# Transformer block: relative-position attention and gated expert feed-forward

A Trainium2 kernel in raw Bass, and a series of changes to it. Each change is traced through the code, then its result is given.

Each engine runs its own program in one `nc.Block()`, and all order between engines comes from semaphores. The head loop is a software pipeline of 16 slots per iteration: iteration h runs first score units for head h + 1, second units for head h lagging by `LAG` slots, and position terms for heads h + 3 and h + 4. The position terms go from PSUM banks 6 and 7 through ACT, DVE and Pool into `dq_e` and `ajp`, then by SP DMAs to the DRAM buffers `dq_d` and `aj_d`, and come back sheared, for instance into `WTb` by `load_windows`. PE keeps part of its heads in a hardware loop, where each trip subtracts from its semaphores what two heads add. The expert layers run at head `hm`, between the two parts of the head loop, and `combine` and the projections fill later iterations.

## The inputs

The reference program's inputs, by name, type and shape:

~~~text
L0_attn_x: float32 [4, 1024, 128]
L0_attn_w_qkv: float32 [384, 128]
L0_attn_w_proj: float32 [128, 128]
L0_attn_b_proj: float32 [128]
L0_attn_rpe_q_table: float32 [16, 8, 63]
L0_attn_rpe_k_table: float32 [16, 8, 63]
L0_attn_rpe_v_table: float32 [16, 63, 8]
L0_ffn_gate_w: float32 [64, 128]
L0_ffn_gate_b: float32 [64]
L0_ffn_w1: float32 [64, 88, 128]
L0_ffn_w2: float32 [64, 128, 88]
L0_ffn_w3: float32 [64, 88, 128]
L0_ffn_ws1: float32 [176, 128]
L0_ffn_ws2: float32 [128, 176]
L0_ffn_ws3: float32 [176, 128]
~~~

## The kernel

This version passes the check below. Parts that the changes do not touch are left out, as marked.

~~~python
from contextlib import ExitStack
import concourse.bass as bass
from concourse import mybir
F32 = mybir.dt.float32
BF16 = mybir.dt.bfloat16
I32 = mybir.dt.int32
ALU = mybir.AluOpType
ACT = mybir.ActivationFunctionType
AX = mybir.AxisListType
P = 128
COMBOS = 6
K_PART = [0, 0, 1, 1, 0, 2]
Q_PART = [0, 1, 0, 1, 2, 0]
TILE = 32
WIN = 3 * TILE
SPAN = 6 * TILE
REACH = SPAN + P - 1
VARS = 2
DIST = 4 * TILE - 1
ROW_M = 8
ROW_S = 11
ROW_L = 65
ROW_K = 73
ROWS = 71
IMAGE = ROWS - ROW_S
LOW = DIST - 1
DROW = 1024 + 128
SLOTS = 16
LAG = 6
PAIR = 2
CHUNKS = 4
PITCH = 1024 + TILE
BIG = 1.0e30
def wait(eng, sem, value):
    if not isinstance(value, int) or value > 0:
        eng.wait_ge(sem, value)
def span(lo, hi, half):
    lo, hi = max(lo, 512 * half), min(hi, 512 * half + 512)
    return (lo, hi) if lo < hi else None
def value_variant(r):
    return 1 if r <= -2 else 0
# ... lines 42 to 48 left out
def program(nc, x, wqkvg, w_proj, b_proj, rk_far, rq_far, rk_dist, rq_dist, rv_rows, rv_far,
            gate_b, w13, w2, ws1, ws3, ws2, ident_c, tri_c, kconst_c, vmask_c, slot_c, out):
    B, N, C = x.shape
    T = B * N
    NB = T // P
    G = T // 512
    H = 16
    HD = C // H
    HEADS = B * H
    NJ = N // P
    E = gate_b.shape[1]
    I = w13.shape[3]
    QUADS = E // 4
    assert (T // 512) % 2 == 0 and QUADS % 2 == 0
    SC = float(HD) ** -0.5
    CAP = 64
    hm = 30
    LISTS = 25
    ctx = ExitStack()
    with ctx:
        def sb(name, shape, dt=F32):
            return ctx.enter_context(nc.sbuf_tensor(name, shape, dt))
        def sem(name):
            return ctx.enter_context(nc.semaphore(name))
        def dram(name, shape, dt=F32):
            return nc.dram_tensor(name, shape, dt, kind="Internal").ap()
# ... lines 75 to 83 left out
        X = sb("X", [P, NB, C])
        XNA = sb("XNA", [P, NB, C])
        VR = sb("VR", [P, B, NJ, H, HD])
        TV = sb("TV", [P, H, VARS, HD])
        PT = sb("PT", [P, TILE + NJ * N + TILE])
# ... lines 89 to 98 left out
        WT = sb("WT", [P, PAIR, 2 * N])
# ... lines 100 to 104 left out
        WP = sb("WP", [P, NJ, SPAN])
        TOE = sb("TOE", [P, SPAN, HD])
# ... lines 107 to 122 left out
        KT = sb("KT", [P, CAP + T // 8])
# ... lines 124 to 129 left out
        LG = LGt[:, :].rearrange("p (a e) -> p a e", e=E)
# ... lines 131 to 142 left out
        QB = NB // 4
# ... lines 144 to 149 left out
        KR, CR = WPf[:, 0:512], WPf[:, 512:N]
        QP0, fz = cut(PT, fz, [P, 3, 512], BF16)
        QP = [QP0]
        KP = [cut(TOEf, 0, [P, 3, 512], BF16)[0]]
        CP = [cut(TOEf, 768, [P, 3, 512], BF16)[0]]
# ... lines 155 to 167 left out
        CT = WTf[:, 2 * N:3 * N].rearrange("p (a n) -> p a n", a=2)
# ... lines 169 to 208 left out
        SETS = len(W13)
        assert 8 * I == 704
        XBT = [TOEf[:, 256 * p:256 * p + 256] for p in range(2)]
        EH = [TOEf[0:I, 512 + 256 * p:768 + 256 * p] for p in range(2)]
        EG = [dq_e[0:I, 256 * p:256 * p + 256] for p in range(2)]
        EY = [dq_s[:, 512 * p:512 * p + 256].rearrange("p (a n) -> p a n", n=P) for p in range(2)]
        Y = XNA
        PS = ctx.enter_context(nc.psum_tensor("PS", [P, 8, 512], F32))
        MISC = PS[:, 6:8, :].rearrange("p a b -> p (a b)")
# ... lines 218 to 239 left out
        rows_out, y_in, acc_added, acc_in = sem("rows_out"), [sem(f"y_in{n}") for n in range(4)], sem("acc_added"), sem("acc_in")
        rows1_in, rows2_in, qd_in, ka_in = sem("rows1_in"), sem("rows2_in"), sem("qd_in"), sem("ka_in")
        wt_in = [sem(f"wt_in{q}") for q in range(CHUNKS)]
        s1_ready, s1_read, s2_ready, s2_read = (
            sem("s1_ready"), sem("s1_read"), sem("s2_ready"), sem("s2_read"))
        top_ready, top_psum, top_read, mparts_ready, mrow_in = (
            sem("top_ready"), sem("top_psum"), sem("top_read"), sem("mparts_ready"), sem("mrow_in"))
        dq_psum, dq_copied, dq_out, dq_in = sem("dq_psum"), sem("dq_copied"), sem("dq_out"), sem("dq_in")
        aj_psum, aj_high, aj_copied, aj_mid, aj_parts, aj_out = (
            sem("aj_psum"), sem("aj_high"), sem("aj_copied"), sem("aj_mid"), sem("aj_parts"), sem("aj_out"))
        win_in, toe_in, toe_out = [sem("win_in0"), sem("win_in1")], sem("toe_in"), sem("toe_out")
        y_psum, ym_ready = sem("y_psum"), sem("ym_ready")
# ... lines 252 to 263 left out
        def live(h, c):
            return c is None or 0 <= h < HEADS
        def iterations(eng, body):
            for h in range(-4, hm):
                body(0, h, True)
            yield
            for h in range(hm, HEADS + 2):
                body(0, h, True)
        def routing(h):
            q, j = divmod(h + 3, 7)
            return (q, j) if 0 <= q < 4 else (None, None)
        def fresh(h):
            return h % 2 == 0 or h == hm - 1
        def after(g, count, n=1):
            return not isinstance(g, int) or g + n < count
        def projected(h, s):
            early = G // 2
            return {(HEADS, 10): range(0, early // 2), (HEADS + 1, 0): range(early // 2, early),
                    (None, None): range(early, G)}.get((h, s), ())
        def load_w13(eng, e):
            k = e % SETS
            eng.dma_start(W13[k].rearrange("p (j a) w i -> p j (a w i)", j=2),
                          w13.rearrange("p (j m) w i -> p j m (w i)", j=2)[:, :, 2 * e:2 * e + 2, :].rearrange("p j a n -> p j (a n)")
                          ).then_inc(w13_in[k], 16)
        def load_w2(eng, e):
            k = e % SETS
            eng.dma_start(W2[k][0:I, :, :].rearrange("p (j a) c -> p j (a c)", j=2),
                          w2.rearrange("i (j m) c -> i j m c", j=2)[:, :, 2 * e:2 * e + 2, :].rearrange("i j a c -> i j (a c)")
                          ).then_inc(w2_in[k], 16)
        def place(h):
            pair, r = divmod(h, 2 * H)
            return 2 * pair + r % 2, r // 2
        def rows(t, offset, pattern):
            return bass.AP(t.tensor, offset, pattern)
        ROWS_IN = 16 * 2
        TABLES = 16 * 3
        WINDOWS = 16
        AJ_OUT = 16 * 4
        STORES = 16 * (2 * COMBOS + 4)
        ZEROS = 16 * (4 + 5)
        ACC_ZEROS = 16 * ((T + P) // (2 * (C + E)))
        ROWS_OUT = 16 * (G + 4)
        block = ctx.enter_context(nc.Block())
        @block.sync
        def _(sp):
            def parts_out(dst, src, part, sem_):
# ... lines 310 to 315 left out
            def rows_out_of(img, tok, src, part, sem_):
                for n in range(COMBOS):
                    sp.dma_start(img[:, 0:COMBOS * HD, tok].rearrange("h (d n) t -> h d n t", n=COMBOS)[:, :, n, :],
                                 src[:, part[n], :]).then_inc(sem_, 16)
# ... lines 320 to 329 left out
            sp.dma_start(rvr_s, rv_rows.rearrange("m h d -> m (h d)")).then_inc(w_in, 16)
            sp.dma_start(rev_s, rows(ident_c, 3, [[1, P], [1, P]])).then_inc(w_in, 16)
            sp.dma_start(bp_s, b_proj.partition_broadcast(P)).then_inc(w_in, 16)
            sp.dma_start(gb_s, gate_b.partition_broadcast(P)).then_inc(w_in, 16)
# ... lines 334 to 341 left out
            sp.dma_start(toe_d[:, 0:edge, :].rearrange("h m d -> h (m d)"), Z[0:H, 0:edge * HD]).then_inc(toe_out, 16)
            sp.dma_start(rows(toe_d, (edge + DIST) * HD, [[8 * HD, edge // 8], [REACH * HD, H], [1, 8 * HD]]),
                         dq_e[0:edge // 8, :].rearrange("p (h x) -> p h x", h=H)).then_inc(toe_out, 16)
            sp.dma_start(toe_d[:, edge:edge + DIST, :].rearrange("h m d -> m h d"),
                         Ym[0:DIST, 0:C].rearrange("p (h d) -> p h d", h=H)).then_inc(toe_out, 16)
            for k in range(2):
                sp.dma_start(dq_d[k, :, 0:64], Z[:, 0:64]).then_inc(zeros_out, 16)
                sp.dma_start(dq_d[k, :, 64 + N:DROW], Z[:, 0:DROW - 64 - N]).then_inc(zeros_out, 16)
            each = 3 * 4 * WIN * PITCH // P
            for at in range(0, each, 2 * N):
                n = min(2 * N, each - at)
                sp.dma_start(rows(aj_d, at, [[each, P], [1, n]]), Z[:, :].bitcast(BF16)[:, 0:n]).then_inc(zeros_out, 16)
            sp.wait_ge(zcol_set, 1)
            sp.wait_ge(pads_set, 2)
            for half in range(2):
                tok = slice(half * (T // 2), (half + 1) * (T // 2))
                ones = Q2[0:H, :, :].rearrange("p a n -> p (a n)").unsqueeze(1).broadcast_to([H, 3, 2 * N])
                for img, row in ((q_img, 48), (q_img, 57), (k_img, 51), (k_img, 54)):
                    sp.dma_start(img[:, row:row + 3, tok], ones).then_inc(ones_out, 16)
# ... lines 361 to 370 left out
            for g in range(G):
                stores(g, g % 2, g // 2)
            sp.wait_ge(zeros_out, ZEROS)
            for p in range(2):
                sp.wait_ge(stacks_out[p], STORES * (G // 2))
# ... lines 376 to 379 left out
            def load_rows(h, Qx, Kx, rows_in):
                (b, hh), r = place(h), h % PAIR
                tok = slice(b * N, b * N + N)
                sp.dma_start(Qx[ROW_S:ROWS, r, :], q_img[hh, :, tok]).then_inc(rows_in, 16)
                sp.dma_start(Kx[ROW_S:ROWS, r, :], k_img[hh, :, tok]).then_inc(rows_in, 16)
            def load_dq(h):
                b, hh = place(h)
                tok = slice(b * N, b * N + N)
                wait(sp, dq_psum, h)
                sp.dma_start(Qd[0:48, :], q_img[hh, 0:48, tok]).then_inc(qd_in, 16)
                if h % 2 == 0:
                    sp.dma_start(tabq[0:48, :], tab_stack[hh * HD:hh * HD + HD, :, 0, :].rearrange("d n p -> (d n) p")).then_inc(qd_in, 16)
            def load_aj(h):
                b, hh = place(h)
                tok = slice(b * N, b * N + N)
                wait(sp, aj_psum, 2 * h)
                sp.dma_start(Ka[0:48, :], k_img[hh, 0:48, tok]).then_inc(ka_in, 16)
                if h % 2 == 0:
                    sp.dma_start(tabk[0:48, :], tab_stack[hh * HD:hh * HD + HD, :, 1, :].rearrange("d n p -> (d n) p")).then_inc(ka_in, 16)
            def load_distances(h):
                sp.wait_ge(dq_out, 16 * (h + 1))
                wait(sp, aj_parts, 2 * h)
                sp.dma_start(dq_s[:, :], rows(dq_d, (h % 2) * P * DROW + 1, [[DROW + 1, P], [1, N]])).then_inc(dq_in, 16)
            def load_results(n):
                sp.dma_start(Y[:, 8 * n:8 * n + 8, :], yb_d[n * 1024:(n + 1) * 1024, :].rearrange("(a p) c -> p a c", p=P)).then_inc(y_in[n], 16)
            def iteration(i, c, peeled):
                h = 4 * i + c
                on = lambda n: (not peeled) or 0 <= c + n < HEADS
                if on(-1) and fresh(h - 1):
                    wait(sp, y_psum, h - 1)
                    own = toe_d[bass.ds(place(h - 1)[1], 1), 0:SPAN, :].rearrange("a v d -> a (v d)")
                    sp.dma_start(TOE[:, :, :].rearrange("p a b -> p (a b)"),
                                 rows(own, own.offset, [[HD, P], [1, SPAN * HD]])).then_inc(toe_in, 16)
                if h == hm:
                    load_distances(h + 3)
                if on(0):
                    sp.wait_ge(mparts_ready, h + 1)
                    for n in range(3):
                        sp.dma_start(Q2[ROW_M + n:ROW_M + n + 1, h % PAIR, :].rearrange("p (c j) -> p c j", j=TILE),
                                     mparts[:, n, :]).then_inc(mrow_in, 16)
                if on(2):
                    if h + 1 >= 0:
                        sp.wait_ge(s1_ready, SLOTS * (h + 1) + 1)
                    load_rows(h + 2, Q1, K1, rows1_in)
                if on(4):
                    sp.wait_ge(dq_copied, h + 5)
                    wait(sp, aj_psum, 2 * (h + 3))
                    sp.dma_start(dq_d[h % 2, :, 64:64 + N], dq_e[:, :]).then_inc(dq_out, 16)
                if on(1):
                    if h >= 0:
                        sp.wait_ge(s2_ready, SLOTS * h + 1)
                    load_rows(h + 1, Q2, K2, rows2_in)
                if on(5):
                    load_dq(h + 5)
                if on(4) and h + 4 > 0:
                    load_aj(h + 4)
                if h - hm in (3, 9, 15):
                    load_results((h - hm + 3) // 6)
                if 0 <= h < (T + P) // (2 * (C + E)):
                    n = 2 * (C + E)
                    sp.wait_ge(exb_zeroed, 1)
                    sp.dma_start(acc_d.rearrange("(p a) c -> p (a c)", p=P)[:, n * h:n * h + n],
                                 exb[:, :, :].rearrange("p a c -> p (a c)")).then_inc(acc_zeroed, 16)
# ... lines 443 to 449 left out
                                 LG[:, QB * q:QB * q + QB, :]).then_inc(rows_out, 16)
                if on(3):
                    t = h + 3
                    sp.wait_ge(aj_parts, 2 * t + 2)
                    if t > 2:
                        sp.wait_ge(s1_ready, SLOTS * (t - 3) + 13)
                    for k in range(4):
                        sp.dma_start(rows(aj_d, (t % 3) * 4 * WIN * PITCH + k * WIN * PITCH, [[PITCH, TILE], [TILE * (PITCH - 1), 3], [1, N]]),
                                     ajp[TILE * k:TILE * k + TILE, :, :, :].rearrange("p n j d -> p n (j d)")).then_inc(aj_out, 16)
                if on(4) and h != hm - 1:
                    load_distances(h + 4)
                if h in (13, 16):
                    sp.wait_ge(rows_out, 16 * (G + 3))
                    load_w13(sp, {13: 1, 16: 2}[h])
                    load_w2(sp, {13: 1, 16: 2}[h])
# ... lines 465 to 467 left out
                    load_w13(sp, 3)
                    load_w2(sp, 3)
                if h == 24:
                    sp.wait_ge(key_psum, 4)
                    load_w13(sp, 0)
                    load_w2(sp, 0)
            load_dq(0)
            load_aj(0)
            steps = iterations(sp, iteration)
            next(steps)
            sp.wait_ge(y_psum, hm - 1)
            load_w13(sp, SETS - 1)
            load_w2(sp, SETS - 1)
# ... lines 481 to 492 left out
            for _ in steps:
                pass
            sp.wait_ge(dq_out, 16 * HEADS)
            ov = out.rearrange("b (j p) c -> p (b j) c", p=P)
            for g in range(G):
# ... lines 498 to 501 left out
        def _(pool):
# ... lines 503 to 510 left out
            for J in range(2):
                pool.memset(Vst[:, J, :, :, :], 1.0)
            pool.memset(zcol[:, :], 0.0).then_inc(zcol_set, 1)
            pool.sem_inc(pads_set, 1)
            pool.wait_ge(zcol_set, 1)
            zero_row = zcol[:, :].broadcast_to([P, 512])
            pool.wait_ge(c_in, 16)
            def group(g, p, k2):
                def gstep(ins, k):
                    ins.then_inc(cut_step, 1)
                    pool.wait_ge(cut_step, g * 4 + k)
# ... lines 522 to 554 left out
            def iteration(i, c, peeled):
                h = 4 * i + c
                if 0 <= h - 1 < HEADS:
                    window(h - 1, 0)
                if 0 <= h - 1 - hm < tiles:
                    combine(h - 1 - hm, 1)
                if 0 <= h - 1 < HEADS:
                    window(h - 1, 1)
                if 0 <= h + 3 < HEADS:
                    wait(pool, aj_out, AJ_OUT * (h + 3))
                    for part in range(2):
                        low = ajp[:, 1:3, 4 * part:4 * part + 4, 0:DIST]
                        r1 = dq_s[:, 512 * part:512 * part + 512].rearrange("p (a n) -> p a n", n=P)[:, :, 0:DIST]
                        pool.wait_ge(aj_copied, 2 * h + 7 + part)
                        pool.tensor_copy(low[:, 0], r1).then_inc(aj_mid, 1)
                        pool.wait_ge(aj_mid, 2 * h + 7 + part)
                        pool.tensor_tensor(low[:, 1], r1, low[:, 0], ALU.subtract).then_inc(aj_parts, 1)
                if 0 <= h - (hm - SETS + 1) < SETS - 1:
                    pool.wait_ge(tok_ready, 1)
                    pool.wait_ge(rows_out, ROWS_OUT)
                    pool.wait_ge(acc_zeroed, ACC_ZEROS)
                    dispatch(h - (hm - SETS + 1))
                m = h - hm
                if 0 <= m < tiles:
                    combine(m, 0)
                if m == tiles:
                    pool.wait_ge(acc_added, 32 * tiles)
                    for n in range(4):
                        pool.dma_start(Y[:, 8 * n:8 * n + 8, :],
                                       acc_d[n * 1024:(n + 1) * 1024, :].rearrange("(a p) c -> p a c", p=P)).then_inc(acc_in, 16)
                if m == tiles + 1:
                    pool.wait_ge(acc_in, 64)
                    for g in range(G):
                        pool.tensor_tensor(X[:, 4 * g:4 * g + 4, :], X[:, 4 * g:4 * g + 4, :], Y[:, 4 * g:4 * g + 4, :],
                                           ALU.add).then_inc(y_added, 1)
# ... lines 590 to 600 left out
        def _(pe):
            def mm(o, l, r, start=True, stop=True):
                return pe.matmul(o, l, r, start=start, stop=stop, skip_group_check=True)
            pe.sem_inc(fin_psum, 1)
            pe.wait_ge(tabs_in, 48)
            def transposes(g):
                pe.wait_ge(xn_ready, g + 1)
                wait(pe, z_added, g - 1)
                for q in range(4):
                    ins = pe.transpose(PS[:, 0, q * P:(q + 1) * P], XNA[:, 4 * g + q, :], ident[:, :])
                ins.then_inc(xt_psum, 1)
# ... lines 612 to 653 left out
            def keys_by_expert(q):
                pe.wait_ge(key_ready, q if not isinstance(q, int) else q + 1)
                for a in range(4):
                    ins = pe.transpose(PS[:, 7, a * P:(a + 1) * P], RB[:, 2 * a:2 * a + 2, :].rearrange("p a e -> p (a e)"), ident[:, :])
                ins.then_inc(key_psum, 1)
            def lists_by_slot():
                pe.wait_ge(lists_ready, 1)
                for k in range(2):
                    ins = mm(PS[CAP * k:CAP * k + CAP, 7, 0:tiles], slots[tiles * k:tiles * k + tiles, :],
                             ident[tiles * k:tiles * k + tiles, tiles * k:tiles * k + tiles])
                ins.then_inc(lists_psum, 1)
# ... lines 665 to 681 left out
            def own(sem_, value, per):
                wait(pe, sem_, value - per * gone[0])
# ... lines 684 to 704 left out
            def first_unit(h, u):
                if u == 0:
                    own(rows1_in, ROWS_IN * (h + 1), ROWS_IN)
                if u % 4 == 0:
                    own(wt_in[u // 4], WINDOWS * (h + 1), WINDOWS)
                own(s1_read, SLOTS * h + u - 1, SLOTS)
                scores(u % 2, u % 2, u // 2, h % PAIR, Q1, K1).then_inc(s1_ready, 1)
            def second_unit(h, u):
                if u == 0:
                    own(rows2_in, ROWS_IN * (h + 1), ROWS_IN)
                    own(mrow_in, 48 * (h + 1), 48)
                own(s2_read, SLOTS * h + u - 1, SLOTS)
                scores(2 + u % 2, u % 2, u // 2, h % PAIR, Q2, K2).then_inc(s2_ready, 1)
            def values(h, J):
                p = h % 2
# ... lines 720 to 733 left out
                PTJ = PT[:, TILE + N * J:TILE + N * J + N].rearrange("p (t q x) -> p t q x", q=4, x=TILE)
# ... lines 735 to 742 left out
            def near():
                edges = [x for b in range(4) for x in ((b, -1), (20 + b, 1))]
                for b, k in [(4 + 8 * g + a, 0) for a in range(8) for g in range(2)] + edges:
                    g, a = divmod((b - 4) % 16, 8)
                    J0, J1 = max(0, -k), min(NJ, NJ - k)
                    ins = mm(PS[64 * g:64 * g + 64, 6, 64 * a + 8 * (J0 + k):64 * a + 8 * (J1 + k)],
                             TOE[:, SPAN - 8 * b - 8:SPAN - 8 * b, :].rearrange("p a b -> p (a b)"), WP[:, J0:J1, 8 * b:8 * b + 8],
                             start=k == 0 and a == 0)
                ins.then_inc(y_psum, 1)
            def project(groups, heads):
                def columns_of(g):
                    wait(pe, pj_Tc, g - 1)
                    for q in range(4):
                        ins = pe.transpose(PS[:, g % 2, q * P:(q + 1) * P], VR[:, g // 2, 2 * q + g % 2, :, :].rearrange("p h d -> p (h d)"), ident[:, :])
                    ins.then_inc(pj_T, 1)
# ... lines 758 to 768 left out
            def dq_free(h):
                wait(pe, dq_copied, min(h, HEADS))
            def aj_free(h):
                wait(pe, aj_copied, 2 * min(h, HEADS))
            def top_free(h):
                own(top_read, min(h, HEADS), 1)
            def fin_free(h):
                own(on_ready, min(h, HEADS), 1)
            def iteration(h, looped):
                on = lambda n: looped or 0 <= h + n < HEADS
                q_r, j_r = (None, None) if looped else routing(h)
                for s in range(SLOTS):
                    if s == 0 and j_r == 3:
                        pe.wait_ge(key_read, q_r + 1)
                    if s == 2 and h == LISTS + 1:
                        dq_free(h + 4)
                        aj_free(h + 3)
                        lists_by_slot()
                    if s == 4 and h == LISTS + 1:
                        pe.wait_ge(tok_read, 1)
                    if not looped and projected(h, s):
                        project(projected(h, s), HEADS // 2)
                    if on(1):
                        first_unit(h + 1, s)
                    if s == 1 and on(0):
                        own(top_ready, h + 1, 1)
                        if not looped:
                            dq_free(h + 4)
                            aj_free(h + 3)
                            fin_free(h - 2)
                        pe.transpose(PS[0:TILE, 6, 0:P], top[:, :], ident[:, :]).then_inc(top_psum, 1)
                    if s == 4 and on(4):
                        own(qd_in, TABLES * ((h + 4) // 2) + (TABLES if h % 2 else 32), TABLES // 2)
                        top_free(h + 1)
                        if looped:
                            pe.wait_ge(key_read, key_turn)
                        else:
                            fin_free(h - 2)
                            aj_free(h + 3)
                        for a in range(2):
                            ins = mm(MISC[:, 512 * a:512 * a + 512], tabq[:, :], Qd[:, 512 * a:512 * a + 512])
# ... lines 810 to 812 left out
                    if s < LAG and on(-1):
                        second_unit(h - 1, s + SLOTS - LAG)
                    if s == 11 and on(-2):
                        if looped:
                            pe.wait_ge(aj_copied, aj_turn)
                        else:
                            aj_free(h + 4)
                            top_free(h + 1)
                            dq_free(h + 5)
                        own(o_copied, h - 1, 1)
                        for a in range(2):
                            ins = pe.transpose(MISC[:, a * P:a * P + P], Oev[:, h % 2, a * P:a * P + P], ident[:, :])
                        ins.then_inc(fin_psum, 1)
                    if s == 7 and on(3):
                        if looped:
                            pe.wait_ge(dq_copied, dq_turn)
                        else:
                            top_free(h + 1)
                            dq_free(h + 5)
                        own(dq_in, 16 * (h + 4), 16)
                        own(ka_in, TABLES * ((h + 3) // 2) + (32 if h % 2 else TABLES), TABLES // 2)
                        for part in range(2):
                            bank = 6 + part
                            for a in range(4):
                                J = 4 * part + a
# ... lines 838 to 840 left out
                            for a in range(4):
                                J = 4 * part + a
                                ins = mm(PS[:, bank, a * P:a * P + DIST], Ka[:, J * P:(J + 1) * P], tabk[:, 0:DIST],
                                         start=False)
                            ins.then_inc(aj_psum, 1)
                    if s == 13 and on(-1):
                        fin_free(h - 1)
                        if looped:
                            for part in range(2):
                                pe.wait_ge(win_in[part], heads_done)
                        else:
                            top_free(h + 1)
                            aj_free(h + 4)
                            dq_free(h + 5)
                            for part in range(2):
                                pe.wait_ge(win_in[part], h)
                        own(toe_in, 16 * sum(fresh(k) for k in range(h)), 8)
                        near()
                    if s == 13 and j_r == 2:
                        dq_free(h + 5)
                        aj_free(h + 4)
                        keys_by_expert(q_r)
                    if s == 13 and looped and h < hm:
                        with pe.If_eq(heads_done, key_head):
                            pe.reg_add(key_head, key_head, 7)
                            pe.reg_add(key_turn, key_turn, 1)
                            keys_by_expert(key_turn)
                    if s == 13 and looped:
                        pe.reg_add(heads_done, heads_done, 1)
                        pe.reg_add(dq_turn, dq_turn, 1)
                        pe.reg_add(aj_turn, aj_turn, 2)
                    if s == 15 and on(-1):
# ... lines 873 to 879 left out
                    if s % 2 and s < LAG + 3 and on(-1):
                        values(h - 1, (s - LAG - 3 + SLOTS) // 2)
            def pairs(h, n, keys_done):
                pe.reg_mov(heads_done, h)
                pe.reg_mov(dq_turn, h + 5)
                pe.reg_mov(aj_turn, 2 * (h + 4))
                pe.reg_mov(key_turn, keys_done)
                pe.reg_mov(key_head, 7 * keys_done - 1)
                with nc.Fori(0, n, engines=[pe.engine], hint_back_edge=True, head_slot={pe.engine: 0}):
                    iteration(h, True)
                    iteration(h + 1, True)
                    pe.sem_inc(s1_read, -2 * SLOTS)
                    pe.sem_inc(s2_read, -2 * SLOTS)
                    pe.sem_inc(rows1_in, -2 * ROWS_IN)
                    pe.sem_inc(rows2_in, -2 * ROWS_IN)
                    for q in range(CHUNKS):
                        pe.sem_inc(wt_in[q], -2 * WINDOWS)
                    pe.sem_inc(mrow_in, -2 * 48)
                    pe.sem_inc(v_ready, -2)
                    pe.sem_inc(o_copied, -2)
                    pe.sem_inc(top_ready, -2)
                    pe.sem_inc(top_read, -2)
                    pe.sem_inc(on_ready, -2)
                    pe.sem_inc(ym_ready, -2)
                    pe.sem_inc(dq_in, -2 * 16)
                    pe.sem_inc(toe_in, -16)
                    pe.sem_inc(qd_in, -TABLES)
                    pe.sem_inc(ka_in, -TABLES)
                gone[0] += 2 * n
            for h in range(-4, 2):
                iteration(h, False)
            pairs(2, (LISTS - 1) // 2, 1)
            for h in range(LISTS + 1, hm):
                iteration(h, False)
            pe.wait_ge(dq_copied, hm + 4)
            own(s1_read, SLOTS * (hm + 1), SLOTS)
            own(s2_read, SLOTS * hm - LAG, SLOTS)
            def columns_of_four(e):
                p, k = e % 2, e % SETS
# ... lines 919 to 952 left out
            pe.wait_ge(ex_yc, QUADS)
            pairs(hm, (HEADS - 4 - hm) // 2, 4)
            for h in range(HEADS - 4, HEADS + 2):
                iteration(h, False)
            project(projected(None, None), HEADS)
        @block.scalar
        def _(act):
            act.wait_ge(stats_ready, 1)
            act.activation(rstd, rstd, ACT.Sqrt).then_inc(rstd_ready, 1)
            def columns(g, p):
                act.wait_ge(xt_psum, g + 1)
                wait(act, sh_psum, 2 * g - 2)
                act.activation(XT[:, p, :], PS[:, 0, :], ACT.Copy).then_inc(xt_ready, 1)
# ... lines 966 to 989 left out
            def route_exps(q):
                act.wait_ge(route_max, q + 1)
                act.activation(RB[:, :, :].rearrange("p a e -> p (a e)"), RB[:, :, :].rearrange("p a e -> p (a e)"),
                               ACT.Exp).then_inc(route_exp, 1)
            def keys_out(q):
                act.wait_ge(key_psum, q + 1)
                wait(act, list_of, q)
                act.activation(KT[:, CAP:CAP + 512], PS[:, 7, :], ACT.Copy).then_inc(key_read, 1)
            def halves_together():
                act.wait_ge(halves_ready, 1)
                for k in range(2):
                    act.activation(KT[0:E, CAP * k:CAP * k + CAP], lists[E * k:E * k + E, :], ACT.Copy).then_inc(halves_in, 1)
            def exps(i, c, u):
                h = 4 * i + c
                act.wait_ge(s2_ready, SLOTS * h + u + 1)
                J, half = u // 2, u % 2
                if isinstance(h, int) and h == 0 and u == 0:
                    act.wait_ge(pt_free, 1)
                if half == 0:
                    wait(act, pv_done, NJ * (h - 1) + J + 1)
                    wait(act, win_in[J // 4], h)
                act.activation(PT[:, TILE + N * J + 512 * half:TILE + N * J + 512 * half + 512],
                               PS[:, 2 + u % 2, :], ACT.Exp).then_inc(s2_read, 1)
            def project(groups):
                for g in groups:
                    act.wait_ge(pj_T, g + 1)
                    wait(act, pj_y, g - 1)
                    act.activation(CT[:, g % 2, :].rearrange("p (t q x) -> p q t x", q=4, x=TILE),
                                   PS[:, g % 2, :].rearrange("p (q t x) -> p q t x", q=4, x=TILE), ACT.Copy).then_inc(pj_Tc, 1)
            def load_windows(t, q):
                if not 0 <= t < HEADS:
                    return
                act.wait_ge(aj_out, AJ_OUT * (t + 1))
                wait(act, s2_ready, SLOTS * (t - 2) + 4 * q + 4)
                if t == 1:
                    act.wait_ge(s1_ready, 4 * q + 1)
                shear = rows(aj_d, (t % 3) * 4 * WIN * PITCH + TILE - 1 + 2 * P * q, [[PITCH - 1, WIN], [WIN * PITCH, 4], [1, 2 * P]])
                act.dma_start(WTb[0:WIN, t % PAIR, :, 2 * q:2 * q + 2, :].rearrange("p s j n -> p s (j n)"), shear).then_inc(wt_in[q], 16)
            def iteration(i, c, peeled):
                h = 4 * i + c
                on = lambda n: (not peeled) or 0 <= c + n < HEADS
                for s in range(SLOTS):
                    if projected(h if peeled else -1, s):
                        project(projected(h, s))
                    if s == 4 and on(4):
                        act.wait_ge(dq_psum, h + 5)
                        wait(act, dq_out, 16 * (h + 4))
                        act.activation(dq_e[:, :], MISC, ACT.Copy).then_inc(dq_copied, 1)
                    if s in (7, 8) and on(3):
                        part = s - 7
                        act.wait_ge(aj_psum, 2 * h + 7 + part)
                        wait(act, aj_out, AJ_OUT * (h + 3))
                        act.activation(ajp[:, 0, 4 * part:4 * part + 4, 0:DIST],
                                       PS[:, 6 + part, :].rearrange("p (a n) -> p a n", n=P)[:, :, 0:DIST],
                                       ACT.Copy).then_inc(aj_high, 1)
                    if s == 12 and routing(h)[1] == 0:
                        route_exps(routing(h)[0])
                    if s == 0 and h == LISTS:
                        halves_together()
                    if s == 14 and routing(h)[1] == 2:
                        keys_out(routing(h)[0])
                    if s >= LAG and on(0):
                        exps(i, c, s - LAG)
                    if s < LAG and on(-1):
                        exps(i, c - 1, s + SLOTS - LAG)
                    if s in (1, 5):
                        load_windows(h + 1, 2 + s // 4)
                    if s in (9, 13):
                        load_windows(h + 2, s // 13)
                    if s == 4 and on(-2):
                        act.wait_ge(rel_done, h - 1)
                        act.wait_ge(fin_psum, h - 1)
                        act.activation(Oev[:, c % 2, :], PS[:, 4 + c % 2, 0:256], ACT.Copy).then_inc(o_copied, 1)
            steps = iterations(act, iteration)
            next(steps)
            act.wait_ge(y_psum, hm - 1)
            act.wait_ge(dq_out, 16 * (hm + 4))
            def copy_columns(e, p):
                act.wait_ge(ex_T, e + 1)
                wait(act, ex_h, e - 1)
                act.activation(XBT[p], PS[:, p, 0:256], ACT.Copy).then_inc(ex_Tc, 1)
            def silu(e, p):
                act.wait_ge(ex_h, e + 1)
                wait(act, ex_g, e - 1)
                act.activation(EH[p], PS[0:I, 2 + p, 0:256], ACT.Silu).then_inc(ex_silu, 1)
            act.wait_ge(aj_out, AJ_OUT * (hm + 3))
            copy_columns(0, 0)
            silu(0, 0)
# ... lines 1078 to 1089 left out
        def _(dve):
            n = [0]
            def step(ins):
                n[0] += 1
                ins.then_inc(dve_step, 1)
                dve.wait_ge(dve_step, n[0])
# ... lines 1096 to 1112 left out
            step(dve.tensor_scalar(rstd, rstd, 1e-5, None, ALU.add))
            dve.sem_inc(stats_ready, 1)
            dve.wait_ge(rstd_ready, 1)
            step(dve.reciprocal(rstd, rstd))
# ... lines 1117 to 1122 left out
            def shared_add(g):
                dve.wait_ge(z_psum, g + 1)
                dve.tensor_tensor(X[:, bass.ds(g * 4, 4), :], X[:, bass.ds(g * 4, 4), :],
                                  PS[:, 0, :].rearrange("p (q c) -> p q c", q=4), ALU.add).then_inc(z_added, 1)
            PER = 4
            def far_half(g, p, gstep):
                dve.wait_ge(cf_ready, g + 1)
                gstep(dve.tensor_tensor(CR[0:64, :], CF[0:64, :], CP[p][0:64, 0, :], ALU.subtract))
                dve.tensor_copy(CP[p][0:64, 1, :], CR[0:64, :]).then_inc(c_half, 1)
            def group(g, p, k2):
                k = [0]
                def gstep(ins):
                    k[0] += 1
                    ins.then_inc(dve_step, 1)
                    dve.wait_ge(dve_step, g * PER + (base + k[0]))
# ... lines 1138 to 1202 left out
            def over_e(a):
                return a.unsqueeze(2).broadcast_to([P, QB, E])
# ... lines 1205 to 1276 left out
            step(dve.memset(PS[:, 5, 0:256], 0.0))
            dve.memset(ajp[:, :, :, DIST:P], 0.0)
            def project(groups):
                dve.wait_ge(y_added, G)
                for g in groups:
                    dve.wait_ge(pj_y, g + 1)
                    dve.tensor_tensor(X[:, g * 4:g * 4 + 4, :], X[:, g * 4:g * 4 + 4, :],
                                      PS[:, 2 + g % 2, :].rearrange("p (a c) -> p a c", a=4), ALU.add).then_inc(pj_add, 1)
            dve.sem_inc(psum_zeroed, 1)
            def iteration(i, c, peeled):
                h = 4 * i + c
                on = lambda m: (not peeled) or 0 <= c + m < HEADS
                for s in range(SLOTS):
                    if projected(h if peeled else -1, s):
# ... lines 1291 to 1295 left out
                    if on(1):
                        dve.wait_ge(s1_ready, SLOTS * (h + 1) + s + 1)
                        dve.tensor_reduce(tops[:, (h + 1) % 2, s // 2, 16 * (s % 2):16 * (s % 2) + 16],
                                          PS[:, s % 2, :].rearrange("p (c i) -> p c i", i=TILE), AX.X, ALU.max,
                                          apply_transpose=True).then_inc(s1_read, 1)
                    if s == 1 and on(0):
                        def hstep(ins, m):
                            ins.then_inc(max_step, 1)
                            dve.wait_ge(max_step, 4 * h + m)
                        dve.wait_ge(top_psum, h + 1)
                        wait(dve, s2_ready, SLOTS * (h - 1) + 1)
                        dve.tensor_reduce(mx[:, 0, :], PS[0:TILE, 6, 0:P].rearrange("p (g j) -> p j g", g=4), AX.X, ALU.max,
                                          negate=True).then_inc(top_read, 1)
# ... lines 1309 to 1325 left out
                        dve.reciprocal(rden[:, :, :], o[:, :, :, HD]).then_inc(rden_ready, 1)
                        dve.wait_ge(rden_ready, h - 1)
                        b, kind = place(hh)
                        dst = VR[:, b, :, kind, :].rearrange("p (q a) d -> p q a d", a=2)
                        dve.tensor_tensor(dst, o[:, :, :, 0:HD], rden[:, :, :].unsqueeze(3).broadcast_to([P, 4, 2, HD]),
                                          ALU.mult).then_inc(on_ready, 1)
                    if s in (8, 9) and on(3):
                        part = s - 8
                        dve.wait_ge(aj_high, 2 * h + 7 + part)
                        src = PS[:, 6 + part, :].rearrange("p (a n) -> p a n", n=P)[:, :, 0:DIST]
                        dst = dq_s[:, 512 * part:512 * part + 512].rearrange("p (a n) -> p a n", n=P)[:, :, 0:DIST]
                        dve.tensor_tensor(dst, src, ajp[:, 0, 4 * part:4 * part + 4, 0:DIST],
                                          ALU.subtract).then_inc(aj_copied, 1)
                    if s == 13 and on(-1):
# ... lines 1340 to 1345 left out
                    q_r, j_r = routing(h)
                    if q_r is not None:
                        route(q_r, j_r, s)
                    if h == LISTS and s in (3, 5, 8, 10, 11, 12, 14, 15):
# ... lines 1350 to 1352 left out
                if c == -1:
                    dve.wait_ge(zeros_out, ZEROS)
                    dve.wait_ge(toe_out, 48)
                    for p in range(2):
# ... lines 1357 to 1362 left out
            def silu(e, p, k):
                dve.wait_ge(ex_silu, e + 1)
                wait(dve, ex_y, e - 1)
                dve.tensor_tensor(EG[p], PS[0:I, 2 + p, 256:512], EH[p], ALU.mult).then_inc(ex_g, 1)
            def weighted(e):
# ... lines 1368 to 1375 left out
                ins.then_inc(ex_yc, 1)
            dve.wait_ge(aj_out, AJ_OUT * (hm + 3))
            silu(0, 0, 0)
            for e in range(QUADS):
# ... lines 1380 to 1387 left out
def kernel(**inputs):
# ... lines 1389 to 1392 left out
    H, HD, NBK = a["attn_rpe_q_table"].shape
    C = H * HD
    E, D = a["ffn_gate_w"].shape
    I = a["ffn_w1"].shape[1]
    f32 = np.float32
    def by_distance(table, sign):
        return table[..., np.clip(sign * (np.arange(P) - (DIST // 2)), -31, 31) + 31]
    def rows_by_distance(table, sign):
        return by_distance(table, sign).reshape(C, P)
    def far(table, lower, upper):
        t = np.zeros((H, HD, 2, H), f32)
        for h in range(H):
            t[h, :, 0, h] = table[h, :, lower]
            t[h, :, 1, h] = table[h, :, upper]
        return t.reshape(C, 2 * H)
# ... lines 1408 to 1444 left out
    for name, v in arrays.items():
        v = np.ascontiguousarray(v)
        feed[f"in_{name}"] = v
        args.append(nc.dram_tensor(f"in_{name}", v.shape, mybir.dt.from_np(v.dtype), kind="ExternalInput").ap())
    out = nc.dram_tensor("out_0", a["attn_x"].shape, F32, kind="ExternalOutput").ap()
# ... lines 1450 to 1453 left out
~~~

## The check

Each version is built for the chip and then run in the instruction-level simulator with its race detector on. The run must end, and the outputs must be finite and agree with the reference within bounds. A version can fail by a data race (a PSUM bank conflict among them), a semaphore race, a deadlock, NaN or inf, wrong values, a read of memory that it has not written, or a refusal by the build. The simulator fills memory that was never written with NaN and refuses most reads of bytes that still belong to an earlier tile.

## Change 1, to the kernel above

~~~diff
--- before.py
+++ after.py
@@ -298,7 +298,7 @@
         ROWS_IN = 16 * 2
         TABLES = 16 * 3
         WINDOWS = 16
-        AJ_OUT = 16 * 4
+        AJ_OUT = 16 * 3
         STORES = 16 * (2 * COMBOS + 4)
         ZEROS = 16 * (4 + 5)
         ACC_ZEROS = 16 * ((T + P) // (2 * (C + E)))
@@ -400,6 +400,15 @@
                 sp.wait_ge(dq_out, 16 * (h + 1))
                 wait(sp, aj_parts, 2 * h)
                 sp.dma_start(dq_s[:, :], rows(dq_d, (h % 2) * P * DROW + 1, [[DROW + 1, P], [1, N]])).then_inc(dq_in, 16)
+            def load_windows(t, q):
+                if not 0 <= t < HEADS:
+                    return
+                sp.wait_ge(aj_out, AJ_OUT * (t + 1))
+                wait(sp, s2_ready, SLOTS * (t - 2) + 4 * q + 4)
+                if t == 1:
+                    sp.wait_ge(s1_ready, 4 * q + 1)
+                shear = rows(aj_d, (t % 3) * 4 * WIN * PITCH + TILE - 1 + 2 * P * q, [[PITCH - 1, WIN], [WIN * PITCH, 4], [1, 2 * P]])
+                sp.dma_start(WTb[0:WIN, t % PAIR, :, 2 * q:2 * q + 2, :].rearrange("p s j n -> p s (j n)"), shear).then_inc(wt_in[q], 16)
             def load_results(n):
                 sp.dma_start(Y[:, 8 * n:8 * n + 8, :], yb_d[n * 1024:(n + 1) * 1024, :].rearrange("(a p) c -> p a c", p=P)).then_inc(y_in[n], 16)
             def iteration(i, c, peeled):
@@ -412,6 +421,7 @@
                                  rows(own, own.offset, [[HD, P], [1, SPAN * HD]])).then_inc(toe_in, 16)
                 if h == hm:
                     load_distances(h + 3)
+                load_windows(h + 1, 2)
                 if on(0):
                     sp.wait_ge(mparts_ready, h + 1)
                     for n in range(3):
@@ -425,6 +435,7 @@
                     sp.wait_ge(dq_copied, h + 5)
                     wait(sp, aj_psum, 2 * (h + 3))
                     sp.dma_start(dq_d[h % 2, :, 64:64 + N], dq_e[:, :]).then_inc(dq_out, 16)
+                load_windows(h + 1, 3)
                 if on(1):
                     if h >= 0:
                         sp.wait_ge(s2_ready, SLOTS * h + 1)
@@ -433,6 +444,7 @@
                     load_dq(h + 5)
                 if on(4) and h + 4 > 0:
                     load_aj(h + 4)
+                load_windows(h + 2, 0)
                 if h - hm in (3, 9, 15):
                     load_results((h - hm + 3) // 6)
                 if 0 <= h < (T + P) // (2 * (C + E)):
@@ -453,9 +465,9 @@
                     sp.wait_ge(aj_parts, 2 * t + 2)
                     if t > 2:
                         sp.wait_ge(s1_ready, SLOTS * (t - 3) + 13)
-                    for k in range(4):
-                        sp.dma_start(rows(aj_d, (t % 3) * 4 * WIN * PITCH + k * WIN * PITCH, [[PITCH, TILE], [TILE * (PITCH - 1), 3], [1, N]]),
-                                     ajp[TILE * k:TILE * k + TILE, :, :, :].rearrange("p n j d -> p n (j d)")).then_inc(aj_out, 16)
+                    for part in range(3):
+                        sp.dma_start(rows(aj_d, (t % 3) * 4 * WIN * PITCH + part * TILE * (PITCH - 1), [[WIN * PITCH, 4], [PITCH, TILE], [1, N]]),
+                                     ajp[:, part, :, :].rearrange("p j d -> p (j d)")).then_inc(aj_out, 16)
                 if on(4) and h != hm - 1:
                     load_distances(h + 4)
                 if h in (13, 16):
@@ -471,6 +483,7 @@
                     sp.wait_ge(key_psum, 4)
                     load_w13(sp, 0)
                     load_w2(sp, 0)
+                load_windows(h + 2, 1)
             load_dq(0)
             load_aj(0)
             steps = iterations(sp, iteration)
@@ -823,7 +836,7 @@
                         for a in range(2):
                             ins = pe.transpose(MISC[:, a * P:a * P + P], Oev[:, h % 2, a * P:a * P + P], ident[:, :])
                         ins.then_inc(fin_psum, 1)
-                    if s == 7 and on(3):
+                    if s == 8 and on(3):
                         if looped:
                             pe.wait_ge(dq_copied, dq_turn)
                         else:
@@ -1016,15 +1029,6 @@
                     wait(act, pj_y, g - 1)
                     act.activation(CT[:, g % 2, :].rearrange("p (t q x) -> p q t x", q=4, x=TILE),
                                    PS[:, g % 2, :].rearrange("p (q t x) -> p q t x", q=4, x=TILE), ACT.Copy).then_inc(pj_Tc, 1)
-            def load_windows(t, q):
-                if not 0 <= t < HEADS:
-                    return
-                act.wait_ge(aj_out, AJ_OUT * (t + 1))
-                wait(act, s2_ready, SLOTS * (t - 2) + 4 * q + 4)
-                if t == 1:
-                    act.wait_ge(s1_ready, 4 * q + 1)
-                shear = rows(aj_d, (t % 3) * 4 * WIN * PITCH + TILE - 1 + 2 * P * q, [[PITCH - 1, WIN], [WIN * PITCH, 4], [1, 2 * P]])
-                act.dma_start(WTb[0:WIN, t % PAIR, :, 2 * q:2 * q + 2, :].rearrange("p s j n -> p s (j n)"), shear).then_inc(wt_in[q], 16)
             def iteration(i, c, peeled):
                 h = 4 * i + c
                 on = lambda n: (not peeled) or 0 <= c + n < HEADS
@@ -1052,10 +1056,6 @@
                         exps(i, c, s - LAG)
                     if s < LAG and on(-1):
                         exps(i, c - 1, s + SLOTS - LAG)
-                    if s in (1, 5):
-                        load_windows(h + 1, 2 + s // 4)
-                    if s in (9, 13):
-                        load_windows(h + 2, s // 13)
                     if s == 4 and on(-2):
                         act.wait_ge(rel_done, h - 1)
                         act.wait_ge(fin_psum, h - 1)
@@ -1329,8 +1329,8 @@
                         dst = VR[:, b, :, kind, :].rearrange("p (q a) d -> p q a d", a=2)
                         dve.tensor_tensor(dst, o[:, :, :, 0:HD], rden[:, :, :].unsqueeze(3).broadcast_to([P, 4, 2, HD]),
                                           ALU.mult).then_inc(on_ready, 1)
-                    if s in (8, 9) and on(3):
-                        part = s - 8
+                    if s in (9, 10) and on(3):
+                        part = s - 9
                         dve.wait_ge(aj_high, 2 * h + 7 + part)
                         src = PS[:, 6 + part, :].rearrange("p (a n) -> p a n", n=P)[:, :, 0:DIST]
                         dst = dq_s[:, 512 * part:512 * part + 512].rearrange("p (a n) -> p a n", n=P)[:, :, 0:DIST]
~~~

The change moves load_windows from the ACT queue to the SP queue, regroups the aj_d stores from four to three per head with AJ_OUT to match, and shifts two slots. Two things are to be checked: whether no load_windows wait on SP depends on a DMA that SP issues later, and whether the three stores fill the same aj_d addresses from the same ajp elements as the four did.

Head t's stores leave SP in iteration t - 3. `load_windows` waits for their `aj_out` in iteration t - 2 for quarters 0 and 1, and in t - 1 for quarters 2 and 3. Iteration h's `s2_ready` bounds are, in queue order, 16(h-1)+12, 16h, 16h+4 and 16h+8. Second units of head h need `rows2_in`, loaded in iteration h - 1, and `mrow_in`, issued ahead of the last two bounds. Interleaved first units of head h + 1 need `wt_in[0]` and `wt_in[1]` from iteration h - 1, then `wt_in[2]` and `wt_in[3]` from this iteration's first two calls. Every wait rests on DMAs already issued.

The four stores put `ajp` element (32k + i, n, x) at k·WIN·PITCH + 32n(PITCH - 1) + i·PITCH + x. The new destination `[[WIN * PITCH, 4], [PITCH, TILE], [1, N]]` walks k, i, x with `part` as n, and its source walks partition 32k + i, then x: the same pairs. Three DMAs add 48, which is `AJ_OUT`. PE's `aj_copied` wait at slot 11 still covers DVE's subtractions, now at slots 9 and 10.

Verdict: it passes the check.

Result: the version passed the check.

## Change 2, to the kernel above

~~~diff
--- before.py
+++ after.py
@@ -844,12 +844,13 @@
                                          start=False)
                             ins.then_inc(aj_psum, 1)
                     if s == 13 and on(-1):
-                        fin_free(h - 1)
                         if looped:
+                            pe.wait_ge(dq_copied, dq_turn)
                             for part in range(2):
                                 pe.wait_ge(win_in[part], heads_done)
                         else:
                             top_free(h + 1)
+                            fin_free(h - 1)
                             aj_free(h + 4)
                             dq_free(h + 5)
                             for part in range(2):
@@ -858,7 +859,6 @@
                         near()
                     if s == 13 and j_r == 2:
                         dq_free(h + 5)
-                        aj_free(h + 4)
                         keys_by_expert(q_r)
                     if s == 13 and looped and h < hm:
                         with pe.If_eq(heads_done, key_head):
@@ -903,8 +903,8 @@
                     pe.sem_inc(ym_ready, -2)
                     pe.sem_inc(dq_in, -2 * 16)
                     pe.sem_inc(toe_in, -16)
-                    pe.sem_inc(qd_in, -TABLES)
-                    pe.sem_inc(ka_in, -TABLES)
+                    pe.sem_inc(qd_in, -2 * TABLES)
+                    pe.sem_inc(ka_in, -2 * TABLES)
                 gone[0] += 2 * n
             for h in range(-4, 2):
                 iteration(h, False)
~~~

The change replaces the looped fin_free before near() with a dq_copied wait, drops one aj_free before keys_by_expert, and doubles the loop's decrements of qd_in and ka_in. Two things are to be checked: whether those decrements equal what load_dq and load_aj add per two heads and what own subtracts, and whether bank 6's Oev transposes have been read before looped near() overwrites them.

Two consecutive heads add 48 to `qd_in`: 16 each, and 16 more where `h % 2 == 0`. `load_aj` does the same for `ka_in`, and `own` subtracts `TABLES // 2`, 24, per head. A decrement of 96 per trip takes 48 too many. In the second trip PE's slot 4 would wait on `qd_in` for loads that SP holds behind that slot's own `dq_psum`, a deadlock. The decrements stand behind both iterations of the body, so the first trip meets its own fault earlier.

There, at h = 2, slot 11 transposes `Oev` into bank 6; DVE reads it as `o` and increments `on_ready`. The looped `fin_free(h - 1)` waited for `on_ready` 1. Its replacement waits for `dq_copied` 7, ACT's copy into `dq_e`, already awaited at slot 7. `win_in` and `toe_in` do not count that read, and `first_unit(3, 13)` holds DVE only through reduction 11. So `near()` in slot 13 writes bank 6 with nothing ordering it after DVE's read, a collision by the Trainium skill's "PSUM — Partial Sum Buffer".

Verdict: it fails with a data race.

Result: the version failed with a data race.

~~~text
PsumBankConflict: PSUM bank conflict (core 0): PE WRITE(PS) and the earlier DVE READ(PS) both use PSUM bank 6, partitions 0-31, and nothing orders them: the earlier instruction is DVE instruction #405 and engine PE is only synchronized with DVE instructions through #403. Two engines may not access one 2048-byte PSUM bank within the same 32-partition quadrant at the same time, reads included and whether or not their bytes overlap (here partitions 0-127 on DVE and 0-63 on PE): the bank is one single-ported RAM per partition and the hardware does not arbitrate. On trn2 the NEFF runs to completion and NRT reports TRAINIUM_NC_ERROR_TYPE_PSUM_COLLISION (NRT_EXEC_COMPLETED_WITH_ERR, code 1004), a colliding read can return corrupted data and a colliding Activation or DVE write is mostly dropped; measured for every pairing of a PE write, an Activation read or write and a DVE read or write in one block, clean across quadrants and across banks. Order the two with a semaphore wait, or put them on different banks. (neuron-cc's scheduler fences such pairs, in a pass concourse does not run; Tile serializes the accesses to each PSUM bank.)
[cut]
~~~

## Change 3, on top of change 1

~~~diff
--- before.py
+++ after.py
@@ -300,7 +300,7 @@
         WINDOWS = 16
         AJ_OUT = 16 * 3
         STORES = 16 * (2 * COMBOS + 4)
-        ZEROS = 16 * (4 + 5)
+        ZEROS = 16 * 4
         ACC_ZEROS = 16 * ((T + P) // (2 * (C + E)))
         ROWS_OUT = 16 * (G + 4)
         block = ctx.enter_context(nc.Block())
@@ -347,10 +347,6 @@
             for k in range(2):
                 sp.dma_start(dq_d[k, :, 0:64], Z[:, 0:64]).then_inc(zeros_out, 16)
                 sp.dma_start(dq_d[k, :, 64 + N:DROW], Z[:, 0:DROW - 64 - N]).then_inc(zeros_out, 16)
-            each = 3 * 4 * WIN * PITCH // P
-            for at in range(0, each, 2 * N):
-                n = min(2 * N, each - at)
-                sp.dma_start(rows(aj_d, at, [[each, P], [1, n]]), Z[:, :].bitcast(BF16)[:, 0:n]).then_inc(zeros_out, 16)
             sp.wait_ge(zcol_set, 1)
             sp.wait_ge(pads_set, 2)
             for half in range(2):
@@ -1039,8 +1035,8 @@
                         act.wait_ge(dq_psum, h + 5)
                         wait(act, dq_out, 16 * (h + 4))
                         act.activation(dq_e[:, :], MISC, ACT.Copy).then_inc(dq_copied, 1)
-                    if s in (7, 8) and on(3):
-                        part = s - 7
+                    if s in (8, 9) and on(3):
+                        part = s - 8
                         act.wait_ge(aj_psum, 2 * h + 7 + part)
                         wait(act, aj_out, AJ_OUT * (h + 3))
                         act.activation(ajp[:, 0, 4 * part:4 * part + 4, 0:DIST],
~~~

The change removes the zero fill of aj_d, lowers ZEROS to match, and moves ACT's ajp copies from slots 7 and 8 to slots 8 and 9. Two things are to be checked: whether every aj_d element that load_windows reads and a result uses is written by the part stores, and whether no exps now ahead of a copy waits on PE work that needs that copy.

A store row writes elements 0 to 1023, and the next row of its part starts `PITCH`, 1056, later, so elements 1024 to 1055 between such rows are no store's target. `load_windows` steps its 96 rows by `PITCH - 1` from `TILE - 1`, so row i of a part begins at 31 - i + 256q and takes 256 elements. For q = 3 it ends at 1054 - i, which is 31 - i elements beyond 1023: 496 per part, in three parts of four blocks. Only the removed fill wrote them. The simulator holds NaN there, and the quarter-3 DMA reads it towards `WTb` from head 0 on.

The exps now ahead of a copy are units 1 and 2, at slots 7 and 8. `second_unit` waits on `rows2_in`, `mrow_in` and `s2_read`, and unit 2's `pv_done` and `win_in` counts belong to head h - 1. PE first asks for the copied head's `aj_copied` at slot 11, so no circle forms. What decides is the first place: the kernel reads `aj_d` memory that it never wrote.

Verdict: it produces NaN or inf.

Result: the version produced NaN or inf.

~~~text
NonfiniteError: aj_d has 5952 nan elements, 6.0546875%
~~~
